# A change to a kernel

A Trainium2 kernel in raw Bass. Each change is traced through the code before it is run; then its result is given, and at the end why.

## The inputs

From the reference program:

~~~python
kernel_name = 'mk_perceiver_d1_seqx_r4_e4efa0'
~~~

The reference program's inputs, by name, type and shape:

~~~text
x: float32 [8, 64, 256]
ctx_1024: float32 [8, 1024, 256]
L0_xattn_Wq: float32 [256, 1024]
L0_xattn_Wkv: float32 [256, 2048]
L0_xattn_Wo: float32 [1024, 256]
L0_xattn_ln1_w: float32 [256]
L0_xattn_ln1_b: float32 [256]
L0_xattn_ln2_w: float32 [256]
L0_xattn_ln2_b: float32 [256]
L0_attn_norm_w: float32 [256]
L0_attn_norm_b: float32 [256]
L0_attn_W_in: float32 [256, 1024]
L0_attn_conv_w: float32 [512, 4]
L0_attn_conv_b: float32 [512]
L0_attn_x_proj_w: float32 [512, 33]
L0_attn_dt_w: float32 [512]
L0_attn_dt_b: float32 [512]
L0_attn_A_log: float32 [512, 16]
L0_attn_D: float32 [512]
L0_attn_W_out: float32 [512, 256]
L0_ffn_combine_weights: float32 [2048, 8]
L0_ffn_top_idx: int32 [512, 8]
L0_ffn_W1: float32 [8, 256, 1024]
L0_ffn_b1: float32 [8, 1024]
L0_ffn_W2: float32 [8, 1024, 256]
L0_ffn_b2: float32 [8, 256]
~~~

## The kernel

This version passes the check below. Parts that the changes do not touch are left out, as marked.

~~~python
from contextlib import ExitStack
import concourse.bass as bass
from concourse import mybir
F32 = mybir.dt.float32
F32R = mybir.dt.float32r
BF16 = mybir.dt.bfloat16
I32 = mybir.dt.int32
ALU = mybir.AluOpType
ACT = mybir.ActivationFunctionType
X = mybir.AxisListType.X
XY = mybir.AxisListType.XY
ds = bass.ds
P = 128
EPS = 1e-5
def perceiver_kernel(nc, x, ctx_in, Wq, Wkv, Wo, ln1_w, ln1_b, ln2_w, ln2_b,
                     norm_w, norm_b, W_in, conv_w, conv_b, x_proj_w, dt_w, dt_b, A_log, D_skip, W_out,
                     combine_w, top_idx, W1, b1, W2, b2, out):
    B, L, C = x.shape
    S = ctx_in.shape[1]
    INNER = Wq.shape[1]
    DH = 64
    HP = INNER // (2 * DH)
    CK = C // P
    SJ = S // P
    T = B * L
    TT = T // P
    BP = P // L
    DI = conv_w.shape[0]
    DT = DI // P
    TAPS = conv_w.shape[1]
    NS = A_log.shape[1]
    NX = x_proj_w.shape[1]
    E, _, FF = W1.shape
    FT = FF // P
    SC = top_idx.shape[0] // P
    RING = 4
    EG = E // RING
    ROUNDS = T // P
    SCALE = float(DH) ** -0.5
    GT = 4
    MISC = 8
    assert HP == MISC and C == 2 * P and P == 2 * L and SJ == 8 and TT * P == T == 512
    top = ExitStack()
    with top:
        def sem(name):
            return top.enter_context(nc.semaphore(name))
        def sb(stack, name, shape, dt=F32):
            return stack.enter_context(nc.sbuf_tensor(name, shape, dt))
        def row(v):
            return v.rearrange("(a d) -> a d", a=1)
# ... lines 51 to 53 left out
        psum = top.enter_context(nc.psum_tensor("psum", [P, 8, 512], F32))
# ... lines 55 to 109 left out
        def part(*shape):
            size = 1
            for n in shape:
                size *= n
            view = room[:, used[0]:used[0] + size]
            used[0] += size
            return view.rearrange("p (a b) -> p a b", b=shape[-1])
        win = part(CK, 2 * DI)
        wout = part(DT, C)
        NR = 64 + NX
# ... lines 120 to 140 left out
        before = sb(mam, "before", [P, P], BF16)
# ... lines 142 to 206 left out
        TWO = psum[:, 0:2, :]
        CUT = 364
        LG_A, LG_B = psum[:, 0:2, 0:CUT], psum[:, 2, 0:S + L - 2 * CUT]
        TP, PV, OC, MB = [psum[:, 3, :], psum[:, 4, :]], psum[:, 5, 0:C], psum[:, 6, :], psum[:, 7, :]
        XB = (0, 1, 3, 6)
        GB = (0, 6)
# ... lines 213 to 241 left out
        def count(b, hp):
            return HP * b + hp + 1
        def back(b, slot, hp, n):
            if hp >= n:
                return b, slot, hp - n
            if isinstance(b, int) and b == 0:
                return None
            return b - 1, 1 - slot, hp - n + HP
        def apart(eng):
            eng.sem_inc(s_apart, 1)
        def misc_count(b, m):
            return MISC * b + m + 1
        def misc_dst(slot, m, hi):
            if m < 4:
                k, a = m // 2, m % 2
                return (qk_hi if hi else qk_lo)[slot][:, k, a * HP // 2:(a + 1) * HP // 2]\
                    .rearrange("p h a l -> p (h a l)")
            h, k = m % 4 // 2, m % 2
            return (kvt_hi if hi else kvt_lo)[slot][:, k, h * 512:(h + 1) * 512]
        first_groups = list(zip(list(range(4, MISC)) + list(range(4)), (7, 2, 0, 1, 3, 4, 5, 6)))
        def half(slot):
            return slice(slot * L, (slot + 1) * L)
        def all_steps(loops, body, drain):
            body(0, 0, True, None)
            with loops.Fori(0, B // 2 - 1) as p:
                body(2 * p + 1, 1, True, None)
                body(2 * p + 2, 0, True, p)
            body(B - 1, 1, False, None)
            drain(B, 0, B // 2 - 1)
        def further_rounds(eng, do_round):
            eng.wait_ge(r_pos, 2)
            longest = eng.value_load(most_i[0:1, 0:1], min_val=0, max_val=T)
            with eng.If(longest > P):
                with eng.Fori(1, ROUNDS) as r:
                    do_round(r)
# ... lines 277 to 314 left out
            def load_expert(e, i):
                sp.dma_start(w1[i][:], W1[ds(e, 1)].rearrange("a (k p) n -> p (a k) n", p=P)).then_inc(ld_e[i], 16)
                sp.dma_start(w2[i][:], W2[ds(e, 1)].rearrange("a (k p) n -> p (a k) n", p=P)).then_inc(ld_e[i], 16)
# ... lines 318 to 333 left out
            def more_loads(r):
                for e in range(E):
                    sp.wait_ge(f_o, E * r + e - RING + 1)
                    load_expert(e, e % RING)
# ... lines 338 to 345 left out
            def link(ins):
                done[0] += 1
                ins.then_inc(s_pool, 1)
                pool.wait_ge(s_pool, done[0])
# ... lines 350 to 359 left out
            def queries(b):
                pool.wait_ge(s_misc, MISC * (b - 1) + 4)
                apart(pool)
                pool.wait_ge(s_lcur, 3 * b)
                apart(pool)
                for h in range(2):
                    rows = slice(h * DH, (h + 1) * DH)
                    pool.tensor_copy(q_cur[rows, :, h, :], q_t[rows, :, ds(b * L, L)]).then_inc(s_qcur, 1)
                    pool.wait_ge(s_qcur, 2 * b + h + 1)
            def latents(b, slot):
                rows = half(slot)
                flat = x_lat[:].rearrange("p t c -> p (t c)")
                pool.wait_ge(s_klo, b + 1)
                apart(pool)
                pool.tensor_copy(lat_cur[rows], flat[rows, ds((b - slot) * (C // BP), C)]).then_inc(s_lcur, 1)
                pool.wait_ge(s_lcur, 3 * b + 1)
                apart(pool)
                pool.tensor_scalar(cur_hi[rows], lat_cur[rows], 1.0, 0.0, ALU.mult, ALU.add).then_inc(s_lcur, 1)
                pool.wait_ge(s_lcur, 3 * b + 2)
                pool.tensor_tensor(cur_lo[rows], lat_cur[rows], cur_hi[rows].bitcast(F32), ALU.subtract)\
                    .then_inc(s_lcur, 1)
# ... lines 381 to 412 left out
            def body(b, slot, more, pair):
                if more:
                    queries(b + 1)
                    context(b + 1, 1 - slot)
                    latents(b + 1, 1 - slot)
                    pool.wait_ge(s_lcur, 3 * (b + 2))
# ... lines 419 to 462 left out
            def link(ins):
                done[0] += 1
                ins.then_inc(s_dve, 1)
                dve.wait_ge(s_dve, done[0])
            def stats(src, st, mv, j_n):
                for j in range(j_n):
                    last = dve.bn_stats(st[:, j, :], src[:, j, :])
                link(last)
                for j in range(j_n):
                    last = dve.bn_aggr(mv[:, j, :], st[:, j, :])
                return last
            def ctx_stats(b, part):
                if part == 0:
                    dve.wait_ge(ld_ctx, 16 * (b + 1))
                for j in range(part * SJ // 2, (part + 1) * SJ // 2):
                    last = dve.bn_stats(cstat[:, j, :], ctx_nat[:, j, :])
                if part == 1:
                    last.then_inc(s_cst, 1)
                    dve.wait_ge(s_cst, b + 1)
                    apart(dve)
                    for j in range(SJ):
                        last = dve.bn_aggr(cmv[:, j, :], cstat[:, j, :])
                    last.then_inc(s_cmv, 1)
            def misc_lo(b, slot, m, turn=None, where=MB):
                dve.wait_ge(s_mhi, misc_count(b, m if turn is None else turn))
                dve.tensor_tensor(misc_dst(slot, m, False), where,
                                  misc_dst(slot, m, True).bitcast(F32), ALU.subtract).then_inc(s_mlo, 1)
            def ctx_scale(b):
                dve.wait_ge(s_csh, b + 1)
                for j in range(SJ):
                    last = dve.tensor_scalar(ctx_nat[:, j, :], ctx_nat[:, j, :], crstd[:, j:j + 1],
                                             cshift[:, j:j + 1], ALU.mult, ALU.add)
                last.then_inc(s_cz, 1)
# ... lines 496 to 513 left out
            def tail_lo(part, now):
                b, slot, hp = now
                u = hp % 2
                high, low, where, t0, t1 = {"A": (s_hA, s_lA, TP[0], 0, 4), "B": (s_hB, s_lB, TP[1], 4, 8),
                                            "C": (s_hC, s_lC, TP[0], 8, 9)}[part]
                dve.wait_ge(high, count(b, hp))
                rows = slice(0, P) if part != "C" else half(slot)
                dve.tensor_tensor(pt_lo[u][rows, t0:t1, :],
                                  where[rows, 0:(t1 - t0) * P].rearrange("p (t m) -> p t m", m=P),
                                  pt_hi[u][rows, t0:t1, :].bitcast(F32), ALU.subtract).then_inc(low, 1)
# ... lines 524 to 557 left out
            def body(b, slot, more, pair):
                for hp in range(HP):
                    step(b, slot, hp, True, more, pair)
            def drain(b, slot, pair):
                step(b, slot, 0, False, False, pair)
                for hp in (1, 2, 3):
                    p3 = back(b, slot, hp, 3)
                    if p3[0] is not b:
                        dve.wait_ge(s_yt, count(p3[0], p3[2]))
                        dve.tensor_copy(y_t[:], OC[:, 0:C].rearrange("p (k m) -> p k m", k=CK)).then_inc(s_yte, 1)
                    if hp == 3:
                        dve.wait_ge(s_wo, pair + 1)
                        dve.tensor_tensor(x1[:, ds(pair, 1), :], x1[:, ds(pair, 1), :], MB[:, 0:C].unsqueeze(1),
                                          ALU.add).then_inc(s_woe, 1)
# ... lines 572 to 614 left out
            def picks(r):
                if not isinstance(r, int):
                    dve.wait_ge(f_cs, r)
                    dve.wait_ge(f_gat, EG * CK * r)
                    apart(dve)
                    dve.tensor_scalar(slot_of[:], slot_of[:], -float(P), None, ALU.add).then_inc(f_shift, 1)
                    dve.wait_ge(f_shift, r)
                    apart(dve)
                dve.tensor_tensor(pick[:].rearrange("p t e s -> p (t e) s"),
                                  iota_f[:].unsqueeze(1).to_broadcast((P, TT * E, P)),
                                  slot_of[:].rearrange("p t e -> p (t e)").unsqueeze(2).to_broadcast((P, TT * E, P)),
                                  ALU.is_equal).then_inc(f_pick, 1)
# ... lines 627 to 666 left out
                dve.tensor_tensor(read[i][:], state[i][:], psum[:, 5 + i:6 + i, :].to_broadcast((P, DT, T)),
                                  ALU.mult).then_inc(m_rd, 1)
            dve.wait_ge(m_zs, 1)
            for d in range(DT):
                dve.wait_ge(m_acc, NS + d)
                link(dve.scalar_tensor_tensor(out=conv[:, d, :], in0=xc[:, d, :], scalar=dvec[:, 3, d:d + 1],
                                              in1=psum[:, d, :], op0=ALU.mult, op1=ALU.add))
                dve.tensor_tensor(conv[:, d, :], conv[:, d, :], zs[:, d, :], ALU.mult).then_inc(m_y, 1)
            dve.wait_ge(m_x1m, 1)
            for t in range(TT):
                dve.wait_ge(m_yo, t + 1)
                dve.tensor_tensor(x1[:, t, :], x1[:, t, :], psum[:, 4 + t, 0:C], ALU.add).then_inc(m_out, 1)
            for t in range(TT):
                dve.wait_ge(m_out, t + 1)
                dve.bn_stats(fstat[:, t, :], x1[:, t, :]).then_inc(f_bn, 1)
            for t in range(TT):
                dve.wait_ge(f_bn, t + 1)
                last = dve.bn_aggr(fmv[:, t, :], fstat[:, t, :])
            last.then_inc(f_stat, 1)
            dve.wait_ge(f_rs, 1)
            for t in range(TT):
                last = dve.tensor_scalar(f_nat[:, t, :], x1[:, t, :], fmv[:, t, 0:1], frstd[:, t:t + 1],
                                         ALU.subtract, ALU.mult)
                last.then_inc(f_ln, 1)
            for t in range(TT):
                dve.wait_ge(f_hi_done, t + 1)
                dve.tensor_tensor(f_lo[:, t, :], f_nat[:, t, :], f_hi[:, t, :].bitcast(F32), ALU.subtract)\
                    .then_inc(f_lo_done, 1)
            def expert_round(r):
                dve.wait_ge(f_cs, r + 1)
                apart(dve)
                dve.tensor_reduce(coef_slot[:], psum[:, 4, 0:2 * E].rearrange("p (e h) -> p e h", h=2), X, ALU.add)\
                    .then_inc(f_cse, 1)
                dve.wait_ge(f_cse, r + 1)
                apart(dve)
                with dve.Fori(0, EG) as q:
                    for i in range(RING):
                        e = E * r + RING * q + i
                        dve.wait_ge(f_o, e + 1)
                        dve.tensor_scalar(o_s[:], psum[:, 4 + i % 2, 0:C], coef_slot[:, ds(RING * q + i, 1)], None,
                                          ALU.mult).then_inc(f_os, 1)
                        dve.wait_ge(f_oh, e + 1)
                        dve.tensor_tensor(o_lo[:], o_s[:], o_hi[:].bitcast(F32), ALU.subtract).then_inc(f_ol, 1)
                    dve.wait_ge(f_sc, EG * r + q + 1)
                    for k in range(CK):
                        dve.tensor_tensor(acc_t[:, k, :], acc_t[:, k, :], psum[:, 6 + k, :], ALU.add)\
                            .then_inc(f_sce, 1)
                    dve.wait_ge(f_sce, CK * (EG * r + q + 2))
            dve.wait_ge(f_b2e, CK)
            dve.sem_inc(f_sce, CK)
            expert_round(0)
            def next_round(r):
                picks(r)
                expert_round(r)
            further_rounds(dve, next_round)
            dve.sem_inc(f_all, ROUNDS)
            for t in range(TT):
                dve.wait_ge(f_fin, t + 1)
                dve.tensor_tensor(res_nat[:, t, :], x1[:, t, :], psum[:, t, 0:C], ALU.add).then_inc(f_done, 1)
        @block.scalar
        def _(act):
            for g in range(HP // 2):
                act.wait_ge(s_pwk, g + 1)
                act.activation(wk_t[:, 2 * g:2 * g + 2, :], TP[g % 2].rearrange("p (a c) -> p a c", c=C), ACT.Copy)\
                    .then_inc(s_pwke, 1)
            act.wait_ge(s_platt, 1)
            act.activation(latt[:], TWO, ACT.Copy).then_inc(s_pevac, 1)
            act.activation(latt_hi[:], TWO, ACT.Copy).then_inc(s_pevac, 1)
            for t in range(HP):
                act.wait_ge(s_pq, t + 1)
                act.activation(q_t[:, t, :], psum[:, 5 + t % 2, :], ACT.Copy).then_inc(s_pqe, 1)
            act.wait_ge(s_pqe, HP)
            act.wait_ge(s_id, 1)
            for h in range(2):
                rows = slice(h * DH, (h + 1) * DH)
                act.activation(q_cur[rows, :, h, :], q_t[rows, :, 0:L], ACT.Copy).then_inc(s_qcur, 1)
            def misc_hi(b, slot, m, turn=None, where=MB):
                act.wait_ge(s_misc, misc_count(b, m if turn is None else turn))
                act.activation(misc_dst(slot, m, True), where, ACT.Copy).then_inc(s_mhi, 1)
            def own_rows(b, slot):
                for src, dst in ((latt_hi, kvt_hi), (latt_lo, kvt_lo)):
                    act.activation(dst[slot][:, :, S:], src[:, :, ds(b * L, L)].bitcast(F32), ACT.Copy)\
                        .then_inc(s_own, 1)
            for n, (m, bank) in enumerate(first_groups):
                misc_hi(0, 0, m, n, psum[:, bank, :])
            act.wait_ge(s_pevac, 2)
            act.wait_ge(s_plo, 1)
            own_rows(0, 0)
            def tail_hi(part, now):
                b, slot, hp = now
                u = hp % 2
                turned, high, where, t0, t1 = {"A": (s_tA, s_hA, TP[0], 0, 4), "B": (s_tB, s_hB, TP[1], 4, 8),
                                               "C": (s_tC, s_hC, TP[0], 8, 9)}[part]
                act.wait_ge(turned, count(b, hp))
                rows = slice(0, P) if part != "C" else half(slot)
                act.activation(pt_hi[u][rows, t0:t1, :],
                               where[rows, 0:(t1 - t0) * P].rearrange("p (t m) -> p t m", m=P), ACT.Copy)\
                    .then_inc(high, 1)
            def mean_value(now):
                b, slot, hp = now
                act.wait_ge(s_pv, count(b, hp))
                act.wait_ge(s_rd, count(b, hp))
                before = back(b, slot, hp, 1)
                if before:
                    act.wait_ge(s_yt, count(before[0], before[2]))
                act.activation(y_n[:], PV, ACT.Copy, scale=rden[slot][:, hp:hp + 1]).then_inc(s_y, 1)
            def keep_out(now, pair):
                b, slot, hp = now
                act.wait_ge(s_o, count(b, hp))
                if slot == 0 and pair is not None:
                    act.wait_ge(s_wo, pair + 1)
                act.activation(o_t[:, hp, slot * L:(slot + 1) * L], OC[:, C:C + L], ACT.Copy).then_inc(s_oe, 1)
            def step(b, slot, hp, live, more, pair):
                p1, p2, p3 = (back(b, slot, hp, n) for n in (1, 2, 3))
                if p3:
                    mean_value(p3)
                if p1:
                    if p3:
                        act.wait_ge(s_pv, count(p3[0], p3[2]))
                    tail_hi("A", p1)
                    tail_hi("B", p1)
                if live:
                    act.wait_ge(s_nb, count(b, hp))
                    if p2:
                        act.wait_ge(s_tC, count(p2[0], p2[2]))
                    act.activation(prob[hp % 2][:, 0:2 * CUT].rearrange("p (a n) -> p a n", n=CUT), LG_A, ACT.Exp,
                                   bias=nbias[slot][:, hp:hp + 1], scale=SCALE,
                                   accum_out=den_part[slot][:, hp, 0:1])
                    act.activation(prob[hp % 2][:, 2 * CUT:], LG_B, ACT.Exp, bias=nbias[slot][:, hp:hp + 1],
                                   scale=SCALE, accum_out=den_part[slot][:, hp, 1:2]).then_inc(s_exp, 1)
                if p1:
                    tail_hi("C", p1)
                if p3:
                    keep_out(p3, pair if hp >= 3 else None)
                if more:
                    misc_hi(b + 1, 1 - slot, hp)
                    if hp == MISC - 1:
                        own_rows(b + 1, 1 - slot)
            def body(b, slot, more, pair):
                for hp in range(HP):
                    step(b, slot, hp, True, more, pair)
            def drain(b, slot, pair):
                step(b, slot, 0, False, False, None)
                for hp in (1, 2):
                    p3 = back(b, slot, hp, 3)
                    mean_value(p3)
                    keep_out(p3, None)
            all_steps(act, body, drain)
            act.wait_ge(ld_mam, 16 * 12)
            act.activation(a_neg[:], a_neg[:], ACT.Exp).then_inc(m_aneg, 1)
            act.wait_ge(m_aneg, 1)
            act.activation(a_neg[:], a_neg[:], ACT.Copy, scale=-1.0).then_inc(m_aneg, 1)
            act.wait_ge(m_xt, 2)
            act.activation(xn_t[:, 1, :], psum[:, 1, :], ACT.Identity, scale=nwb[:, 0, 1:2], bias=nwb[:, 1, 1:2])\
                .then_inc(m_xte, 1)
            act.wait_ge(m_pad, 2)
            for d in range(DT):
                act.wait_ge(m_xz, d + 1)
                act.activation(xpad[:, d, :, TAPS - 1:], psum[:, XB[d % 4], :].rearrange("p (b l) -> p b l", l=L),
                               ACT.Copy).then_inc(m_xze, 1)
                act.wait_ge(m_xze, d + 1)
                act.activation(conv[:, d, :].rearrange("p (b l) -> p b l", l=L), xpad[:, d, :, 0:L], ACT.Identity,
                               scale=convw[:, d, 0:1], bias=dvec[:, 0, d:d + 1]).then_inc(m_tap, 1)
            for d in range(DT):
                act.wait_ge(m_conv, d + 1)
                act.activation(xc[:, d, :], conv[:, d, :], ACT.Silu).then_inc(m_xc, 1)
            act.wait_ge(r_b1, 1)
            act.activation(b1_t[:], psum[:, 5, 0:E * FT], ACT.Copy).then_inc(r_b1e, 1)
            act.wait_ge(m_dbc, 1)
            act.activation(dbc[:], psum[0:NR, 2, :], ACT.Copy).then_inc(m_dhi, 1)
            act.activation(exp_warm[:, 0:1], a_neg[:, 0, 0:1], ACT.Exp)
            act.wait_ge(m_dt0, 2)
            for d in range(DT):
                act.activation(read[0][:, d, :], psum[:, 2, :], ACT.Abs, scale=dvec[:, 1, d:d + 1],
                               bias=dvec[:, 2, d:d + 1]).then_inc(s_act, 1)
            for d in range(DT):
                act.wait_ge(s_act, d + 1)
                act.activation(read[0][:, d, :], read[0][:, d, :], ACT.Exp, scale=-1.0).then_inc(s_act, 1)
            for d in range(DT):
                act.wait_ge(s_act, DT + d + 1)
                act.activation(read[1][:, d, :], read[0][:, d, :], ACT.Ln, bias=1.0).then_inc(m_dta, 1)
            def b_row(n):
                act.wait_ge(m_b, n + 1)
                if n == 2:
                    act.wait_ge(m_drv0, 1)
                elif n > 2:
                    act.wait_ge(m_drv, n - 2)
                act.activation(bmat[n % 2][:], psum[:, 4, :], ACT.Copy).then_inc(m_bs, 1)
            act.activation(exp_warm[:, 1:2], a_neg[:, 0, 0:1], ACT.Exp)
            for n in range(2):
                b_row(n)
            for n in range(NS):
                i = n % 2
                if n >= 2:
                    act.wait_ge(m_scan, n - 1)
                for d in range(DT):
                    if n == 0:
                        act.wait_ge(m_dts, d + 1)
                    last = act.activation(dec[i][:, d, :], dts[:, d, :], ACT.Exp, scale=a_neg[:, d, n:n + 1])
                last.then_inc(m_dec, 1)
                if n == 0:
                    for d in range(DT):
                        act.wait_ge(m_xz, DT + d + 1)
                        act.activation(zs[:, d, :], psum[:, XB[d % 4], :], ACT.Copy).then_inc(m_xze, 1)
                job = n - 5
                if 0 <= job < E:
                    act.wait_ge(f_turn, job + 1)
                    act.activation(pick_t[:, job, :], psum[:, 7, :], ACT.Copy).then_inc(f_turned, 1)
                elif job == E:
                    act.wait_ge(f_ct, 1)
                    act.activation(coef_t[:], psum[0:E, 7, :], ACT.Copy).then_inc(f_cte, 1)
                elif job == E + 1:
                    act.wait_ge(f_b2, 1)
                    act.activation(acc_t[:, 0, :], psum[:, 7, :], ACT.Copy).then_inc(f_b2e, 1)
                elif job == E + 2:
                    act.wait_ge(f_b2, 2)
                    act.activation(acc_t[:, 1, :], psum[:, 7, :], ACT.Copy).then_inc(f_b2e, 1)
                if n + 2 < NS:
                    b_row(n + 2)
            act.wait_ge(m_xze, 2 * DT)
            act.activation(zs[:], zs[:], ACT.Silu).then_inc(m_zs, 1)
            def turned(r, half):
                for e in range(half * RING, (half + 1) * RING):
                    act.wait_ge(f_turn, E * r + e + 1)
                    act.activation(pick_t[:, e, :], psum[:, 4 + e % RING, :], ACT.Copy).then_inc(f_turned, 1)
            def expert_round(r):
                for g in range(EG):
                    for k in range(CK):
                        act.wait_ge(f_gat, CK * EG * r + CK * g + k + 1)
                        act.activation(xg_t[:, k, g * RING:(g + 1) * RING, :],
                                       psum[:, GB[g] + k, :].rearrange("p (e s) -> p e s", s=P), ACT.Copy)\
                            .then_inc(f_gate, 1)
                with act.Fori(0, EG) as q:
                    for i in range(RING):
                        e = E * r + RING * q + i
                        for f in range(FT):
                            act.wait_ge(f_h, FT * e + f + 1)
                            act.activation(hid[:, f, :], psum[:, f % 4, 0:P], ACT.Gelu_apprx_tanh,
                                           bias=b1_t[:, ds(FT * (RING * q + i) + f, 1)]).then_inc(f_he, 1)
                        act.wait_ge(f_os, e + 1)
                        act.activation(o_hi[:], o_s[:], ACT.Copy).then_inc(f_oh, 1)
            for t in range(TT):
                act.wait_ge(f_ln, t + 1)
                act.activation(f_hi[:, t, :], f_nat[:, t, :], ACT.Copy).then_inc(f_hi_done, 1)
            expert_round(0)
            def next_round(r):
                turned(r, 0)
                turned(r, 1)
                expert_round(r)
            further_rounds(act, next_round)
        @block.tensor
        def _(pe):
            pe.wait_ge(s_id, 1)
            pe.wait_ge(ld_wk, 16)
            for g in range(HP // 2):
                if g >= 2:
                    pe.wait_ge(s_pwke, g - 1)
                for a in range(2):
                    for k in range(CK):
                        last = pe.transpose(TP[g % 2][:, (2 * a + k) * P:(2 * a + k + 1) * P],
                                            wk_nat[:, k, (2 * g + a) * P:(2 * g + a + 1) * P], ident[:])
                last.then_inc(s_pwk, 1)
            pe.wait_ge(s_pln, 1)
            for k in range(CK):
                for t in range(TT):
                    last = pe.transpose(psum[:, k, t * P:(t + 1) * P], x_lat[:, t, k * P:(k + 1) * P], ident[:])
            last.then_inc(s_platt, 1)
            pe.wait_ge(s_pevac, 1)
            pe.wait_ge(ld_wq, 16)
            for t in range(HP):
                if t >= 2:
                    pe.wait_ge(s_pqe, t - 1)
                for k in range(CK):
                    last = pe.matmul(psum[:, 5 + t % 2, :], wq_sb[:, k, t * P:(t + 1) * P], latt[:, k, :],
                                     start=(k == 0), stop=(k == CK - 1))
                last.then_inc(s_pq, 1)
            def misc(b, slot, m, after=None, where=MB):
                if after is not None:
                    pe.wait_ge(s_woe, after)
                if not (isinstance(b, int) and b == 0):
                    pe.wait_ge(s_mlo, misc_count(b, m) - 1)
                if m < 4:
                    k, a = m // 2, m % 2
                    if m == 0:
                        pe.wait_ge(s_qcur, 2 * b + 2)
                    for n in range(HP // 2):
                        hp = a * HP // 2 + n
                        last = pe.matmul(where[:, n * P:(n + 1) * P], wk_t[:, hp, k * P:(k + 1) * P],
                                         q_cur[:, hp].rearrange("p a l -> p (a l)"), start=True, stop=True)
                else:
                    h, k = m % 4 // 2, m % 2
                    if k == 0:
                        pe.wait_ge(s_cn, 2 * b + h + 1)
                    for j in range(4):
                        last = pe.transpose(where[:, j * P:(j + 1) * P], ctx_nat[:, 4 * h + j, k * P:(k + 1) * P],
                                            ident[:])
                last.then_inc(s_misc, 1)
            pe.wait_ge(s_pwke, HP // 2)
            for n, (m, bank) in enumerate(first_groups):
                if n == 2:
                    pe.wait_ge(s_plo, 1)
                if bank == 5:
                    pe.wait_ge(s_pqe, HP)
                misc(0, 0, m, where=psum[:, bank, :])
            def logits(b, slot, hp):
                for k in range(CK):
                    for q, x_ in ((qk_hi, kvt_hi), (qk_hi, kvt_lo), (qk_lo, kvt_hi)):
                        w = q[slot][:, k, hp].rearrange("p a l -> p (a l)")
                        first, final = k == 0 and q is qk_hi and x_ is kvt_hi, k == CK - 1 and q is qk_lo
                        for n in range(3):
                            x0, x1_ = n * CUT, min((n + 1) * CUT, S + L)
                            last = pe.matmul(psum[:, n, 0:x1_ - x0], w, x_[slot][:, k, x0:x1_],
                                             start=first, stop=final)
                last.then_inc(s_lg, 1)
            def turn(now, part):
                b, slot, hp = now
                if part == "C":
                    pe.wait_ge(s_lA, count(b, hp))
                    apart(pe)
                    if slot == 0:
                        last = pe.transpose(TP[0][0:L, 0:P], prob[hp % 2][:, S:S + L], ident[:])
                    else:
                        last = pe.matmul(TP[0][half(slot), 0:P], prob[hp % 2][:, S:S + L], ident[:],
                                         start=True, stop=True)
                    last.then_inc(s_tC, 1)
                    return
                before = back(b, slot, hp, 1)
                if before:
                    pe.wait_ge(s_lC, count(before[0], before[2]))
                for n, done in ((0, s_tA), (1, s_tB)):
                    for j in range(4):
                        last = pe.transpose(TP[n][:, j * P:(j + 1) * P],
                                            prob[hp % 2][:, (4 * n + j) * P:(4 * n + j + 1) * P], ident[:])
                    last.then_inc(done, 1)
            def times_rows(now):
                b, slot, hp = now
                pe.wait_ge(s_lC, count(b, hp))
                if hp == 0:
                    pe.wait_ge(s_klo, b + 1)
                    pe.wait_ge(s_lcur, 3 * b + 3)
                before = back(b, slot, hp, 1)
                if before:
                    pe.wait_ge(s_y, count(before[0], before[2]))
                u = hp % 2
                for j in range(SJ):
                    for w, x_ in ((pt_hi, kvn_hi), (pt_hi, kvn_lo), (pt_lo, kvn_hi)):
                        pe.matmul(PV, w[u][:, j, :], x_[slot][:, j, :],
                                  start=(j == 0 and w is pt_hi and x_ is kvn_hi), stop=False)
                rows = half(slot)
                for n, (w, x_) in enumerate(((pt_hi, cur_hi), (pt_hi, cur_lo), (pt_lo, cur_hi))):
                    last = pe.matmul(PV, w[u][rows, SJ, :], x_[rows], start=False, stop=(n == 2))
                last.then_inc(s_pv, 1)
            def turn_value(now):
                b, slot, hp = now
                pe.wait_ge(s_y, count(b, hp))
                before = back(b, slot, hp, 1)
                if before:
                    pe.wait_ge(s_oe, count(before[0], before[2]))
                for k in range(CK):
                    last = pe.transpose(OC[:, k * P:(k + 1) * P], y_n[:, k * P:(k + 1) * P], ident[:])
                last.then_inc(s_yt, 1)
            def head_out(now):
                b, slot, hp = now
                pe.wait_ge(s_yte, count(b, hp))
                for h in range(2):
                    for k in range(CK):
                        last = pe.matmul(OC[h * DH:(h + 1) * DH, C:C + L],
                                         wv[:, k, (2 * hp + h) * DH:(2 * hp + h + 1) * DH],
                                         y_t[:, k, h * L:(h + 1) * L], start=(k == 0), stop=(k == CK - 1))
                last.then_inc(s_o, 1)
            def out_proj(pair, seen, first=0, final=HP):
                pe.wait_ge(s_oe, HP * (2 * pair + 1) + final)
                pe.wait_ge(s_mlo, seen)
                for hp in range(first, final):
                    last = pe.matmul(MB[:, 0:C], o_t[:, hp, :], wo[:, hp, :], start=(hp == 0), stop=(hp == HP - 1))
                if final == HP:
                    last.then_inc(s_wo, 1)
            def step(b, slot, hp, live, more, pair):
                p1, p2, p3 = (back(b, slot, hp, n) for n in (1, 2, 3))
                if live:
                    if hp == 0:
                        pe.wait_ge(s_mlo, MISC * (b + 1))
                        pe.wait_ge(s_own, 2 * (b + 1))
                    if p1:
                        pe.wait_ge(s_exp, count(p1[0], p1[2]))
                    logits(b, slot, hp)
                if p1:
                    if not live:
                        pe.wait_ge(s_exp, count(p1[0], p1[2]))
                    turn(p1, "AB")
                if p3:
                    turn_value(p3)
                if slot == 0 and hp == 3 and pair is not None:
                    out_proj(pair, misc_count(b + 1, hp) - 1)
                if p2:
                    times_rows(p2)
                if p1:
                    turn(p1, "C")
                if p3:
                    head_out(p3)
                if more:
                    misc(b + 1, 1 - slot, hp, pair + 1 if slot == 0 and hp == 3 and pair is not None else None)
            def body(b, slot, more, pair):
                for hp in range(HP):
                    step(b, slot, hp, True, more, pair)
            def drain(b, slot, pair):
                step(b, slot, 0, False, False, None)
                turn_value(back(b, slot, 1, 3))
                times_rows(back(b, slot, 1, 2))
                head_out(back(b, slot, 1, 3))
                out_proj(pair, MISC * B, 0, HP - 2)
                turn_value(back(b, slot, 2, 3))
                head_out(back(b, slot, 2, 3))
                out_proj(pair, MISC * B, HP - 2, HP)
            pe.wait_ge(ld_wvo, 48)
            all_steps(pe, body, drain)
            for t in range(TT):
                pe.wait_ge(m_ln, t + 1)
                for k in range(CK):
                    last = pe.transpose(psum[:, k, t * P:(t + 1) * P], xn[:, t, k * P:(k + 1) * P], ident[:])
                    if t == TT - 1:
                        last.then_inc(m_xt, 1)
            pe.wait_ge(m_xte, 2)
            def in_proj(t):
                if t >= 4:
                    pe.wait_ge(m_xze, t - 3)
                for k in range(CK):
                    last = pe.matmul(psum[:, XB[t % 4], :], win[:, k, t * P:(t + 1) * P], xn_t[:, k, :],
                                     start=(k == 0), stop=(k == CK - 1))
                last.then_inc(m_xz, 1)
            for t in range(DT):
                in_proj(t)
            pe.wait_ge(r_oh, 1)
            for e in range(E):
                for j in range(SC):
                    last = pe.matmul(psum[:, 7, e * TT:(e + 1) * TT], onehot[:, j * E + e, :],
                                     onetile[:, j * E + e, :], start=(j == 0), stop=(j == SC - 1))
            last.then_inc(r_cnt, 1)
            in_proj(DT)
            in_proj(DT + 1)
            def list_slots():
                pe.wait_ge(r_val, 2)
                upto = psum[:, 7, 64:64 + TT * E].rearrange("p (t e) -> p t e", e=E)
                pe.matmul(upto, before[:], valid[:], start=True, stop=False)
                for t in range(TT - 1):
                    pe.matmul(upto[:, t + 1:, :], ones[:], valid[:, t:t + 1, :].to_broadcast((P, TT - 1 - t, E)),
                              start=False, stop=(t == TT - 2))
                for t in range(TT):
                    last = pe.matmul(psum[:, 7, 128:128 + E], ones[:], valid[:, t, :], start=(t == 0),
                                     stop=(t == TT - 1))
                last.then_inc(r_pre, 1)
            pe.wait_ge(ld_comb, 32)
            pe.transpose(psum[:, 5, 0:E * FT], b1_rows[:], ident[0:E * FT, 0:E * FT]).then_inc(r_b1, 1)
            for d in range(DT):
                pe.wait_ge(m_xc, d + 1)
                last = pe.matmul(psum[0:NR, 2, :], wxp[:, d, :], xc[:, d, :], start=(d == 0), stop=(d == DT - 1))
            last.then_inc(m_dbc, 1)
            list_slots()
            def spread(where, r):
                same = pair_r[:, r:r + 1].to_broadcast((NR, P))
                return pe.matmul(where, same, dbc[:], start=True, stop=True)
            pe.wait_ge(m_dlo, 1)
            pe.wait_ge(m_sel, 1)
            spread(psum[:, 2, :], 0)
            pe.wait_ge(r_b1e, 1)
            spread(psum[:, 5, :], 0).then_inc(m_dt0, 2)
            for t in range(DT + 2, 2 * DT):
                in_proj(t)
            def spread_in(n):
                if n >= 1:
                    pe.wait_ge(m_bs, n)
                spread(psum[:, 4, :], 1 + n).then_inc(m_b, 1)
            def spread_out(n):
                if n >= 2:
                    pe.wait_ge(m_rd, n - 1)
                spread(psum[:, 5 + n % 2, :], 1 + NS + n).then_inc(m_c, 1)
            def turn_pick(e, bank):
                for t in range(TT):
                    last = pe.transpose(psum[:, bank, t * P:(t + 1) * P], pick[:, t, e, :].bitcast(F32), ident[:])
                last.then_inc(f_turn, 1)
            spread_in(0)
            spread_in(1)
            pe.wait_ge(m_dtu, 1)
            spread_out(0)
            pe.wait_ge(m_xze, 2 * DT)
            spread_out(1)
            spread_in(2)
            for n in range(NS):
                if n + 3 < NS:
                    spread_in(n + 3)
                if n + 2 < NS:
                    spread_out(n + 2)
                pe.wait_ge(m_rd, n + 1)
                for d in range(DT):
                    last = pe.matmul(psum[:, d, :], ident[:], read[n % 2][:, d, :], start=(n == 0),
                                     stop=(n == NS - 1))
                    if n == NS - 1:
                        last.then_inc(m_acc, 1)
                if n < NS - 1:
                    last.then_inc(m_acc, 1)
                job = n - 2
                if 0 <= job < E:
                    if job == 0:
                        pe.wait_ge(f_pick, 1)
                        pe.wait_ge(r_pos, 2)
                    else:
                        pe.wait_ge(f_turned, job)
                    turn_pick(job, 7)
                elif job == E:
                    pe.wait_ge(f_turned, E)
                    for t in range(TT):
                        last = pe.transpose(psum[0:E, 7, t * P:(t + 1) * P], coef[:, t, :], ident[:])
                    last.then_inc(f_ct, 1)
                elif job == E + 1:
                    pe.wait_ge(f_cte, 1)
                    pe.wait_ge(ld_b2, 16)
                    pe.matmul(psum[:, 7, :], b2_sb[:, 0:P], coef_t[:], start=True, stop=True).then_inc(f_b2, 1)
                elif job == E + 2:
                    pe.wait_ge(f_b2e, 1)
                    pe.matmul(psum[:, 7, :], b2_sb[:, P:2 * P], coef_t[:], start=True, stop=True).then_inc(f_b2, 1)
            def turn_picks(r, half):
                for e in range(half * RING, (half + 1) * RING):
                    if half == 1:
                        pe.wait_ge(f_turned, E * r + e - RING + 1)
                    turn_pick(e, 4 + e % RING)
            pe.wait_ge(m_bs, NS)
            pe.wait_ge(m_rd, NS)
            pe.wait_ge(f_b2e, CK)
            for d in range(DT):
                pe.wait_ge(m_y, d + 1)
                for t in range(TT):
                    last = pe.matmul(psum[:, 4 + t, 0:C], conv[:, d, t * P:(t + 1) * P], wout[:, d, :],
                                     start=(d == 0), stop=(d == DT - 1))
                    if d == DT - 1:
                        last.then_inc(m_yo, 1)
            def slot_weights(r):
                pe.wait_ge(f_hl, 1)
                if not isinstance(r, int):
                    pe.wait_ge(f_turned, E * r + RING + 1)
                for e in range(E):
                    for t in range(TT):
                        last = pe.matmul(psum[:, 4, 2 * e:2 * e + 2], pick[:, t, e, :], coef_hl[:, t, e, :],
                                         start=(t == 0), stop=(t == TT - 1))
                last.then_inc(f_cs, 1)
            def expert_round(r):
                for g in range(EG):
                    for k in range(CK):
                        for t in range(TT):
                            for part in (f_hi, f_lo):
                                last = pe.matmul(psum[:, GB[g] + k, :], part[:, t, k * P:(k + 1) * P],
                                                 pick[:, t, g * RING:(g + 1) * RING, :].rearrange("p e s -> p (e s)"),
                                                 start=(t == 0 and part is f_hi), stop=(t == TT - 1 and part is f_lo))
                        last.then_inc(f_gat, 1)
                pe.wait_ge(f_gate, CK * (EG * r + 1))
                def to_tokens(q, i):
                    pe.wait_ge(f_ol, E * r + RING * q + i + 1)
                    if i == 0:
                        pe.wait_ge(f_gate, CK * EG * (r + 1))
                        pe.wait_ge(f_sce, CK * (EG * r + q + 1))
                    for k in range(CK):
                        for part in (o_hi, o_lo):
                            last = pe.matmul(psum[:, 6 + k, :], part[:, k * P:(k + 1) * P],
                                             pick_t[:, ds(RING * q + i, 1), :].rearrange("p e t -> p (e t)"),
                                             start=(i == 0 and part is o_hi), stop=(i == RING - 1 and part is o_lo))
                    return last
                apart(pe)
                with pe.Fori(0, EG) as q:
                    for i in range(RING):
                        e = E * r + RING * q + i
                        pe.wait_ge(ld_e[i], 32 * (EG * r + q + 1))
                        for f in range(FT):
                            if f >= 4:
                                pe.wait_ge(f_he, FT * e + f - 3)
                            for k in range(CK):
                                last = pe.matmul(psum[:, f % 4, 0:P], w1[i][:, k, f * P:(f + 1) * P],
                                                 xg_t[:, k, ds(RING * q + i, 1), :].rearrange("p e s -> p (e s)"),
                                                 start=(k == 0), stop=(k == CK - 1))
                            last.then_inc(f_h, 1)
                        if i > 0:
                            to_tokens(q, i - 1)
                        pe.wait_ge(f_he, FT * (e + 1))
                        if i == 0:
                            pe.wait_ge(f_cse, r + 1)
                        for f in range(FT):
                            last = pe.matmul(psum[:, 4 + i % 2, 0:C], hid[:, f, :], w2[i][:, f, :],
                                             start=(f == 0), stop=(f == FT - 1))
                        last.then_inc(f_o, 1)
                    to_tokens(q, RING - 1).then_inc(f_sc, 1)
            pe.wait_ge(m_out, TT)
            slot_weights(0)
            pe.wait_ge(f_lo_done, TT)
            expert_round(0)
            def next_round(r):
                pe.wait_ge(f_pick, r + 1)
                pe.wait_ge(f_sce, CK * (EG * r + 1))
                turn_picks(r, 0)
                turn_picks(r, 1)
                slot_weights(r)
                expert_round(r)
            further_rounds(pe, next_round)
            pe.wait_ge(f_all, ROUNDS)
            for t in range(TT):
                for k in range(CK):
                    last = pe.transpose(psum[:, t, k * P:(k + 1) * P], acc_t[:, k, t * P:(t + 1) * P], ident[:])
                last.then_inc(f_fin, 1)
_INS = ['x', 'ctx_1024', 'L0_xattn_Wq', 'L0_xattn_Wkv', 'L0_xattn_Wo', 'L0_xattn_ln1_w', 'L0_xattn_ln1_b',
        'L0_xattn_ln2_w', 'L0_xattn_ln2_b', 'L0_attn_norm_w', 'L0_attn_norm_b', 'L0_attn_W_in', 'L0_attn_conv_w',
        'L0_attn_conv_b', 'L0_attn_x_proj_w', 'L0_attn_dt_w', 'L0_attn_dt_b', 'L0_attn_A_log', 'L0_attn_D',
        'L0_attn_W_out', 'L0_ffn_combine_weights', 'L0_ffn_top_idx', 'L0_ffn_W1', 'L0_ffn_b1', 'L0_ffn_W2',
        'L0_ffn_b2']
_OUTS = [((8, 64, 256), 'float32')]
def kernel(**inputs):
    import numpy as _np
    import concourse.bacc as _bacc
    from concourse import mybir as _mybir
    from concourse.bass_utils import run_bass_kernel_spmd as _run
    nc = _bacc.Bacc("TRN2", target_bir_lowering=False, num_devices=1)
    arrays, args = {}, []
    for name in _INS:
        a = _np.ascontiguousarray(inputs[name])
        arrays[f"in_{name}_dram"] = a
        args.append(nc.dram_tensor(f"in_{name}_dram", a.shape, _mybir.dt.from_np(a.dtype), kind="ExternalInput").ap())
    for i, (shape, dtype) in enumerate(_OUTS):
        dt = _mybir.dt.from_np(_np.dtype(dtype))
        args.append(nc.dram_tensor(f"out_{i}_dram", shape, dt, kind="ExternalOutput").ap())
    perceiver_kernel(nc, *args)
    r = _run(nc, [arrays], core_ids=[0])
    got = tuple(r.results[0][f"out_{i}_dram"] for i in range(len(_OUTS)))
    return got[0]
~~~

## The check

Each version is built for the chip and then run in the instruction-level simulator with its race detector on. The run must end, and the outputs must be finite and agree with the reference within bounds. A version can fail by a data race, a semaphore race, a deadlock, NaN or inf, wrong values, a read of memory that it has not written, or a refusal by the build. The simulator fills memory that was never written with NaN and refuses most reads of bytes that still belong to an earlier tile.

## Change 1, to the kernel above

~~~diff
--- before.py
+++ after.py
@@ -864,7 +864,7 @@
                         act.wait_ge(m_dts, d + 1)
                     last = act.activation(dec[i][:, d, :], dts[:, d, :], ACT.Exp, scale=a_neg[:, d, n:n + 1])
                 last.then_inc(m_dec, 1)
-                if n == 0:
+                if n == 1:
                     for d in range(DT):
                         act.wait_ge(m_xz, DT + d + 1)
                         act.activation(zs[:, d, :], psum[:, XB[d % 4], :], ACT.Copy).then_inc(m_xze, 1)
@@ -1148,9 +1148,9 @@
             spread_in(1)
             pe.wait_ge(m_dtu, 1)
             spread_out(0)
+            spread_in(2)
             pe.wait_ge(m_xze, 2 * DT)
             spread_out(1)
-            spread_in(2)
             for n in range(NS):
                 if n + 3 < NS:
                     spread_in(n + 3)
~~~

### Trace

1. The diff, hunk by hunk.
   - Scalar hunk: the four ACT copies of `psum[:, XB[d % 4], :]` into `zs`, each incrementing `m_xze`, move from trip n = 0 to trip n = 1. They touch banks 0, 1, 3, 6, `zs`, `m_xz` and `m_xze`.
   - Tensor hunk: `spread_in(2)` moves ahead of `pe.wait_ge(m_xze, 2 * DT)` and `spread_out(1)`. It touches bank 4, `dbc`, `pair_r`, `m_bs` and `m_b`.

2. Size of DT. In `in_proj`, `pe.wait_ge(m_xze, t - 3)` for the last t = 2·DT−1 asks for 2·DT−4. Those calls precede `spread_in(0)`, while ACT makes z copies only after `b_row(0)`, which waits `m_b >= 1`. The passing kernel therefore needs 2·DT−4 <= DT, so DT <= 4. `psum[:, d, :]` beside `XB` of four banks fits DT = 4. `in_proj(7)` asks for 4, met by the x-half copies alone, so delaying the z copies does not hold `in_proj`.

3. ACT order after the change: `b_row(0)`, `b_row(1)`, four `dec[0]` activations with `m_dec` = 1, `b_row(2)`, `dec[1]` with `m_dec` = 2, the z copies (`m_xze` 5..8), `b_row(3)`. PE order: `spread_in(0)`, `spread_in(1)`, wait `m_dtu`, `spread_out(0)`, `spread_in(2)`, wait `m_xze >= 8`, `spread_out(1)`, loop.

4. Does `b_row(2)` now form a cycle with PE? It waits `m_b >= 3`, the increment of `spread_in(2)`. That call waits `m_bs >= 2`, supplied by `b_row(0)` and `b_row(1)`, both already issued by ACT. Had the PE line stayed below `pe.wait_ge(m_xze, 2 * DT)`, ACT would wait for `m_b` = 3 and PE for `m_xze` = 8. The second hunk removes exactly that cycle.

5. `b_row(2)` also has `act.wait_ge(m_drv0, 1)`. Its incrementer is left out. The guard protects `bmat[0]`, whose first content is published by `m_bs` = 1. Does that producer need something ACT now issues later? The printed lines show no wait for the z copies ahead of `m_bs` = 2, `m_dts`, `m_dec` = 1 or `m_c` = 1. Whether the unseen code waits on `m_xze` before `m_drv0` cannot be read here; nothing printed requires it.

6. At n = 1 there is no `m_scan` wait, since `if n >= 2` guards it. `dec[1]` is its own slot, first used here. The copies wait `m_xz` 5..8, all issued by PE before `spread_in(0)`. So PE receives `m_xze` = 8 and leaves its wait. Then `spread_out(1)` has no `m_rd` wait, because n = 1 is below 2.

7. Loop n = 0 on PE: `spread_in(3)` waits `m_bs >= 3`, given by `b_row(2)`, which preceded the z copies. It increments `m_b` to 4. ACT's `b_row(3)` then needs `m_b >= 4` and `m_drv >= 1`. `spread_out(2)` waits `m_rd >= 1`, whose read uses bank 5 from `spread_out(0)`. A middle trip, n = 7: `spread_in(10)` waits `m_bs >= 10`, from `b_row(9)` at the end of ACT trip 7, as before. At the tail, n = NS−3 skips `spread_in`, and `m_bs` still ends at NS.

8. Bank 4: can `spread_in(2)` overwrite a row being read? `b_row(1)` reads bank 4 and its completion gives `m_bs` = 2, which `pe.wait_ge(m_bs, n)` requires. `b_row(2)` reads only after `m_b` = 3, attached to the matmul itself. Meanwhile z copies read banks 0, 1, 3, 6, so the PSUM collision rule in the Trainium skill is not touched.

9. Banks 0, 1, 3, 6 hold z values longer. Who overwrites them? `spread_out(1)` writes bank 6 and follows `pe.wait_ge(m_xze, 2 * DT)`. The identity matmuls into banks 0..3 come still later on PE. Bank 7 carries routing counts and picks; banks 2 and 5 carry dt and the C rows. No printed writer reaches a z bank before the wait.

10. `zs` readers: ACT's Silu follows `act.wait_ge(m_xze, 2 * DT)`, and DVE follows `m_zs`. These are completion counts, so the new place does not expose a partial `zs`. All `m_xze` increments remain ACT's in the same order, with the same total of 8; no wait can be met by a different increment. Operands are unchanged, so legality and space are untouched. Any use of `m_dec` = 2 or `m_bs` = 3 as a stand-in for z being copied would be in omitted DVE or Pool lines; the printed consumers use `m_xze`.

11. Weighing: the riskiest new access is the early write of bank 4 by `spread_in(2)`, closed by `pe.wait_ge(m_bs, n)` with n = 2. The riskiest wait is `m_drv0` ahead of the z copies, resting on unseen code with no visible tie to them. The two hunks move together consistently, and the forecast is a pass, with a hang as the residual risk.

Verdict before the run: it passes the check (chance of passing: 88 in 100).

### Result

The version passed the check.

## Why change 1 passed

A near version deadlocked:

~~~text
DeadlockException: Deadlock detected!
simulate(): machine quiescent with 41 timeline(s) still parked — deadlock:
  core 0 I-104: parked on SemWait { wait: SyncWait { sync_type: semaphore, id: 201, ant_name: Some("m_scan"), wait_mode: sem_ge_imm, wait_value: Some(16), wait_reg: None }, receive_overhead_ns: 0 }
  core 0 I-1541: parked on SemWait { wait: SyncWait { sync_type: semaphore, id: 198, ant_name: Some("m_z0"), wait_mode: sem_ge_imm, wait_value: Some(2), wait_reg: None }, receive_overhead_ns: 11 }
[cut]
~~~

From that version to this one:

~~~diff
--- before.py
+++ after.py
@@ -1149,7 +1149,7 @@
             pe.wait_ge(m_dtu, 1)
             spread_out(0)
+            spread_in(2)
             pe.wait_ge(m_xze, 2 * DT)
             spread_out(1)
-            spread_in(2)
             for n in range(NS):
                 if n + 3 < NS:
~~~

The easiest place to break is the handshake between ACT and PE just before the state loop. ACT finishes its first trip with `b_row(n + 2)`, here `b_row(2)`, which runs `act.wait_ge(m_b, n + 1)` for 3. Only in its second trip, under `if n == 1`, does it make the z copies that bring `m_xze` to 8. PE supplies `m_b` = 3 through `spread_in(2)`. That line now stands above `pe.wait_ge(m_xze, 2 * DT)` and needs only `m_bs` >= 2, which `b_row(0)` and `b_row(1)` give. ACT therefore passes, copies z, and PE passes.

In the near version `spread_in(2)` stood below that wait and below `spread_out(1)`. PE waited for `m_xze` = 8 and ACT for `m_b` = 3, so neither could move. The message fits: with 41 timelines parked, it prints waits on `m_scan` >= 16 and `m_z0` >= 2, which are likely downstream victims. It does not name the `m_b`/`m_xze` pair in the printed part, so that pair comes from the code.

The early write of bank 4 is safe by `pe.wait_ge(m_bs, n)`, since `m_bs` = 2 means `b_row(1)` has finished reading. Bank 6 is still written by `spread_out(1)` only after `m_xze` = 8.

The trace in hindsight. The forecast was right. Step 4 decided it: it named the exact cycle that the near version ran into, and why the moved `spread_in(2)` avoids it. Steps 7 and 8 recount correctly: `spread_in(3)` needs `m_bs` >= 3 from `b_row(2)`, `spread_in(10)` needs 10 from `b_row(9)`, and the early bank 4 write follows `m_bs` = 2. Step 2 inferred DT = 4 from the `in_proj` waits and the banks, not from a printed shape. Step 5 left open whether the unseen producer of `m_drv0` waits on `m_xze`, and step 10 left open omitted readers of `m_dec` or `m_bs`. The pass settles the first for a hang, and for the second shows no race in the simulator; it settles nothing about the chip.

To carry over. When a batch of evacuations is moved later on one engine past a wait on another engine's semaphore, check that the other engine issues that increment before its own wait for the evacuations. Then check that the increment's instruction, now earlier, still waits for the last reader of the bank it writes.
